# A change to a kernel

A Trainium2 kernel in Tile for eight cores. Each change is traced through the code before it is run; then its result is given, and at the end why.

## The inputs

From the reference program:

~~~python
kernel_name = 'mk_metaformer_d1_conv_nchw256_r2_1e14a9'
~~~

The reference program's inputs, by name, type and shape, before any split over the cores:

~~~text
x: bfloat16 [32, 128, 56, 56]
L0_conv_w: bfloat16 [128, 128, 3, 3]
L0_conv_b: bfloat16 [128]
L0_conv_gamma: bfloat16 [128]
L0_conv_beta: bfloat16 [128]
L0_ffn_attention_mask: bfloat16 [8, 1, 1, 2048]
L0_ffn_wr: bfloat16 [128, 1]
L0_ffn_br: bfloat16 [1]
L0_ffn_w1: bfloat16 [128, 512]
L0_ffn_b1: bfloat16 [512]
L0_ffn_w2: bfloat16 [512, 128]
L0_ffn_b2: bfloat16 [128]
~~~

## The kernel

This version passes the check below.

~~~python
import concourse.bass as bass
from concourse import mybir
from concourse.libnrt import PhysicalAddress, get_dma_mask_from_physical, logical_to_physical_core_id
BF = mybir.dt.bfloat16
F32 = mybir.dt.float32
I32 = mybir.dt.int32
ET = mybir.EngineType
AF = mybir.ActivationFunctionType
ALU = mybir.AluOpType
AX = mybir.AxisListType
NIMG = 4
HW = 56
N = HW * HW
ROWS = 8
CH = ROWS * HW
NCH = N // CH
TP = 112
NS = CH // TP
KK = N // 2 - 1
J = 16
NITER = 5
CHIP = [list(range(8))]
GROUPS = [(0, 2), (2, 4), (4, 6), (6, 7)]
PIECES = [[(0, 1), (1, 2), (2, 4)], [(0, 2), (2, 4)], [(0, 2), (2, 4)], [(0, 2), (2, 4)]]
def input_shard_spec():
    return {"x": (("core_a", "core_b", "hbm"), None, None, None)}
def rsqrt_seed(V, pool, y, x, tag):
    shp = list(x.shape)
    it = pool.tile(shp, I32, name=f"ni_{tag}")
    xh = pool.tile(shp, F32, name=f"nx_{tag}")
    V.tensor_scalar(it[:], x.bitcast(I32), 1, None, ALU.logical_shift_right)
    V.tensor_scalar(y.bitcast(I32), it[:], -1.0, float(0x5F3759DF), ALU.mult, ALU.add)
    V.tensor_scalar(xh[:], x, -0.5, None, ALU.mult)
    return xh
def rsqrt(V, pool, y, x, tag, steps):
    xh = rsqrt_seed(V, pool, y, x, tag)
    t = pool.tile(list(x.shape), F32, name=f"nt_{tag}")
    for _ in range(steps):
        V.tensor_tensor(t[:], y, y, ALU.mult)
        V.tensor_tensor(t[:], t[:], xh[:], ALU.mult)
        V.scalar_tensor_tensor(y, t[:], 1.5, y, ALU.add, ALU.mult)
def rsqrt_col(V, pool, y, x, tag, steps):
    xh = rsqrt_seed(V, pool, y, x, tag)
    t = pool.tile(list(x.shape), F32, name=f"nt_{tag}")
    for _ in range(steps):
        V.tensor_scalar(t[:], y, y, xh[:], ALU.mult, ALU.mult)
        V.scalar_tensor_tensor(y, t[:], 1.5, y, ALU.add, ALU.mult)
def kernel(tc, ins, outs):
    nc = tc.nc
    V, S, P, T = nc.vector, nc.scalar, nc.gpsimd, nc.tensor
    out = outs[0]
    xv = ins["x"].rearrange("b c h w -> b c (h w)")
    ov = out.rearrange("b c h w -> b c (h w)")
    with tc.sbuf_pool(name="keep", bufs=1) as keep:
        X = [keep.tile([128, N], BF, name=f"X{i}") for i in range(NIMG)]
        C = [keep.tile([128, N], BF, name=f"C{i}") for i in range(NIMG)]
        wraw = keep.tile([128, 128, 9], BF, name="wraw")
        nc.sync.dma_start(out=wraw[:], in_=ins["L0_conv_w"].rearrange("o i a b -> o i (a b)"))
        for a, b in [(0, 4), (4, 7)]:
            nc.scalar.dma_start(out=X[0][:, a * CH:b * CH], in_=xv[0][:, a * CH:b * CH])
        for i in range(1, NIMG):
            nc.sync.dma_start(out=X[i][:], in_=xv[i])
        w1 = keep.tile([128, 512], BF, name="w1")
        nc.sync.dma_start(out=w1[:], in_=ins["L0_ffn_w1"][:, :])
        w2 = keep.tile([128, 4, 128], BF, name="w2")
        nc.sync.dma_start(out=w2[:], in_=ins["L0_ffn_w2"].rearrange("(m p) d -> p m d", p=128))
        vecs = keep.tile([128, 8], BF, name="vecs")
        for k, nm in enumerate(["L0_conv_gamma", "L0_conv_beta", "L0_ffn_b2"]):
            nc.sync.dma_start(out=vecs[:, k:k + 1], in_=ins[nm].rearrange("(p o) -> p o", o=1))
        nc.sync.dma_start(out=vecs[:, 3:4], in_=ins["L0_ffn_wr"][:, :])
        nc.sync.dma_start(out=vecs[:, 4:8], in_=ins["L0_ffn_b1"].rearrange("(m p) -> p m", p=128))
        brb = keep.tile([1, 1], BF, name="brb")
        nc.sync.dma_start(out=brb[:], in_=ins["L0_ffn_br"].rearrange("(p o) -> p o", o=1))
        warm = keep.tile([128, 1], F32, name="warm")
        V.memset(warm[:], 0.0)
        S.activation(warm[:], warm[:], AF.Gelu_apprx_tanh)
        ident = keep.tile([128, 128], BF, name="ident")
        V.memset(ident[:], 1.0)
        P.affine_select(out=ident[:], in_=ident[:], pattern=[[-1, 128]], compare_op=ALU.is_equal, fill=0.0, base=0, channel_multiplier=1)
        cmat = keep.tile([128, 128], BF, name="cmat")
        V.tensor_scalar(cmat[:], ident[:], 1.0 / 128, None, ALU.subtract)
        ones = keep.tile([128, 128], BF, name="ones")
        onesf = keep.tile([128, 128], F32, name="onesf")
        mcol = keep.tile([128, 1], BF, name="mcol")
        m1 = keep.tile([128, 4, 32], F32, name="m1")
        jcol = keep.tile([128, 1], F32, name="jcol")
        vf = keep.tile([128, 8], F32, name="vf")
        wrc = keep.tile([128, NCH, 4, 32], BF, name="wrc")
        rb4 = [keep.tile([TP, NS, 4, 32], BF, name=f"rb4{i}") for i in range(2)]
        sta = keep.tile([128, 8, 2], F32, name="sta")
        smine = keep.tile([128, 2], F32, name="smine")
        stepc = keep.tile([128, NITER], F32, name="stepc")
        jstep = keep.tile([128, NITER], F32, name="jstep")
        lo0 = keep.tile([128, 1], F32, name="lo0")
        brc = keep.tile([128, 1], F32, name="brc")
        alpha = keep.tile([128, 1], F32, name="alpha")
        ag = keep.tile([128, 1], F32, name="ag")
        ha2 = keep.tile([128, 1], F32, name="ha2")
        na2 = keep.tile([128, 1], F32, name="na2")
        gm = keep.tile([128, J], F32, name="gm")
        sc = keep.tile([128, 1], F32, name="sc")
        bi = keep.tile([128, 1], F32, name="bi")
        with tc.sbuf_pool(name="p1", bufs=1) as p1, \
                tc.psum_pool(name="ps1", bufs=2) as ps1:
            pads = [p1.tile([128, HW + 2, HW + 2], BF, name=f"pad{i}") for i in range(NIMG)]
            for pad in pads:
                P.memset(pad[:, 0:HW + 2:HW + 1, :], 0.0)
                P.memset(pad[:, 1:HW + 1, 0:HW + 2:HW + 1], 0.0)
            wsum = p1.tile([128, 9], F32, name="wsum")
            V.tensor_reduce(wsum[:], wraw[:].rearrange("o i t -> o t i"), AX.X, ALU.add)
            V.tensor_scalar(wsum[:], wsum[:], 1.0 / 128, None, ALU.mult)
            wc = p1.tile([128, 9, 128], F32, name="wc")
            wsg = p1.tile([128, 9, 128], BF, name="wsg")
            wT = p1.tile([128, 9, 128], BF, name="wT")
            for a in range(0, 9, 3):
                V.tensor_tensor(wc[:, a:a + 3, :], wraw[:].rearrange("o i t -> o t i")[:, a:a + 3, :],
                                wsum[:, a:a + 3].unsqueeze(2).to_broadcast([128, 3, 128]), ALU.subtract)
                S.activation(wsg[:, a:a + 3, :], wc[:, a:a + 3, :], AF.Sign)
                pt = ps1.tile([128, 3, 128], BF, name="pm")
                for t in range(3):
                    T.transpose(pt[:, t, :], wsg[:, a + t, :], ident[:])
                V.tensor_copy(wT[:, a:a + 3, :], pt[:])
            stats = p1.tile([128, NIMG * NCH, 6], F32, name="stats")
            def center(i):
                for a, b in GROUPS:
                    pm = ps1.tile([128, 2, 512], F32, name="pm")
                    for k in range(a, b):
                        T.matmul(pm[:, k - a, 0:CH], cmat[:], X[i][:, k * CH:(k + 1) * CH], start=True, stop=True)
                    S.activation(pads[i][:, 1 + a * ROWS:1 + b * ROWS, 1:1 + HW].rearrange("p (g r) w -> p g r w", r=ROWS),
                                 pm[:, 0:b - a, 0:CH].rearrange("p g (r w) -> p g r w", w=HW), AF.Sign)
            def conv(i):
                pad = pads[i]
                for a, b in GROUPS:
                    pc = ps1.tile([128, 2, 512], F32, name="pc")
                    for t in range(9):
                        dy, dx = divmod(t, 3)
                        for k in range(a, b):
                            T.matmul(pc[:, k - a, 0:CH].rearrange("p (a b) -> p a b", b=HW), wT[:, t, :],
                                     pad[:, k * ROWS + dy:k * ROWS + dy + ROWS, dx:dx + HW], start=t == 0, stop=t == 8)
                    S.activation(C[i][:, a * CH:b * CH].rearrange("p (g n) -> p g n", n=CH), pc[:, 0:b - a, 0:CH], AF.Identity)
                    for k in range(a, b):
                        V.bn_stats(stats[:, i * NCH + k, :], pc[:, k - a, 0:CH])
            center(0)
            for i in range(NIMG):
                if i + 1 < NIMG:
                    center(i + 1)
                conv(i)
                if i == 0:
                    wa = p1.tile([128, 9, 128], F32, name="wa")
                    S.activation(wa[:], wc[:], AF.Abs)
                    V.tensor_scalar(wa[:], wa[:], 1.0, None, ALU.min, ALU.add, accum_out=alpha[:])
                    V.tensor_scalar(alpha[:], alpha[:], 1.0 / 1152, None, ALU.mult)
                    V.memset(ones[:], 1.0)
                    V.memset(onesf[:], 1.0)
                    V.memset(mcol[:], 1.0 / 128)
                    for r in rb4:
                        V.memset(r[:], 0.0)
                    V.memset(m1[:], 0.0)
                    mv4 = m1[:, :, 0:28].rearrange("p q (r c) -> p q r c", c=NCH)
                    V.memset(m1[:, :, 0:28], 1.0)
                    P.affine_select(out=mv4, in_=mv4, pattern=[[-32, 4], [-NCH, 4], [0, NCH]], compare_op=ALU.is_ge, fill=0.0, base=0, channel_multiplier=1)
                    V.tensor_reduce(jcol[:], mv4[:, :, :, 0], AX.XY, ALU.add)
                    P.affine_select(out=mv4, in_=mv4, pattern=[[32, 4], [NCH, 4], [0, NCH]], compare_op=ALU.is_ge, fill=0.0, base=NCH - 1, channel_multiplier=-1)
                    V.tensor_copy(gm[:].rearrange("p (q r) -> p q r", r=4), mv4[:, :, :, 0])
                    V.memset(wrc[:], 0.0)
                    V.tensor_scalar(ha2[:], alpha[:], alpha[:], 0.5, ALU.mult, ALU.mult)
                    V.tensor_scalar(na2[:], ha2[:], -2.0, None, ALU.mult)
                if i == 1:
                    V.tensor_copy(vf[:], vecs[:])
                    V.tensor_tensor(ag[:], alpha[:], vf[:, 0:1], ALU.mult)
                    for c in range(NCH):
                        V.tensor_copy(wrc[:, c, :, c:c + 3 * NCH + 1:NCH], vecs[:, 3:4].unsqueeze(2).to_broadcast([128, 4, 4]))
                    wr2 = p1.tile([128, 1], F32, name="wr2")
                    V.tensor_tensor(wr2[:], vf[:, 3:4], vf[:, 3:4], ALU.mult)
                    pw = ps1.tile([128, 2], F32, name="pm")
                    T.matmul(pw[:, 0:1], onesf[:], wr2[:], start=True, stop=True)
                    brf = p1.tile([1, 1], F32, name="brf")
                    V.tensor_copy(brf[:], brb[:])
                    T.matmul(pw[:, 1:2], onesf[0:1, :], brf[:], start=True, stop=True)
                    wn = p1.tile([128, 1], F32, name="wn")
                    V.tensor_copy(wn[:], pw[:, 0:1])
                    V.tensor_copy(brc[:], pw[:, 1:2])
                    rad = p1.tile([128, 1], F32, name="rad")
                    rsqrt_col(V, p1, rad[:], wn[:], "r", 3)
                    V.tensor_tensor(rad[:], rad[:], wn[:], ALU.mult)
                    V.tensor_scalar(rad[:], rad[:], 11.5, 1e-20, ALU.mult, ALU.add)
                    for k in range(NITER):
                        V.tensor_scalar(stepc[:, k:k + 1], rad[:], 2.0 / (J + 1) ** (k + 1), None, ALU.mult)
                    V.tensor_scalar(jstep[:], stepc[:], jcol[:], None, ALU.mult)
                    V.tensor_tensor(lo0[:], brc[:], rad[:], ALU.subtract)
            mv = p1.tile([128, 2], F32, name="mv")
            V.bn_aggr(mv[:], stats[:].rearrange("p a b -> p (a b)"))
            V.tensor_scalar(smine[:, 0:1], mv[:, 0:1], 0.125, None, ALU.mult)
            e2 = p1.tile([128, 1], F32, name="e2")
            V.scalar_tensor_tensor(e2[:], mv[:, 0:1], mv[:, 0:1], mv[:, 1:2], ALU.mult, ALU.add)
            V.tensor_scalar(smine[:, 1:2], e2[:], 0.125, None, ALU.mult)
        recv = {}
        for i in range(NIMG):
            for p, (a, b) in enumerate(PIECES[i]):
                w = (GROUPS[b - 1][1] - GROUPS[a][0]) * CH
                if i < 1:
                    recv[i, p] = [keep.tile([128, w], BF, name=f"rv{i}_{p}_{k}") for k in range(7)]
                else:
                    recv[i, p] = [nc.dram_tensor(f"rvd{i}_{p}_{k}", [128, w], BF) for k in range(7)]
        order = list(recv)
        flat = [b[:] for r in recv.values() for b in r]
        pid = nc.sync.partition_id()
        with tc.sbuf_pool(name="p2", bufs=2) as p2, \
                tc.psum_pool(name="ps2", bufs=2) as ps2, \
                tc.collective(replica_groups=CHIP, shared_outs=[sta[:]] + flat, sems=1 + len(recv)) as cc:
            cc.remote_dma_broadcast_einops(sta[:], smine[:], remote_sem=cc.sems[0], repeat="R p f -> S p R f")
            cc.wait_inc(cc.sems[0], 16, acquire=[sta[:]])
            tot = p2.tile([128, 2], F32, name="tot", bufs=1)
            V.tensor_reduce(tot[:], sta[:].rearrange("p r f -> p f r"), AX.X, ALU.add)
            nv = p2.tile([128, 1], F32, name="nv", bufs=1)
            V.scalar_tensor_tensor(nv[:], tot[:, 0:1], tot[:, 0:1], tot[:, 1:2], ALU.mult, ALU.subtract)
            ve0 = p2.tile([128, 1], F32, name="ve0", bufs=1)
            V.tensor_scalar(ve0[:], nv[:], na2[:], 1e-5, ALU.mult, ALU.add)
            it0 = p2.tile([128, 1], I32, name="it0", bufs=1)
            V.tensor_scalar(it0[:], ve0[:].bitcast(I32), 1, None, ALU.logical_shift_right)
            rs = p2.tile([128, 1], F32, name="rs", bufs=1)
            V.tensor_scalar(rs[:].bitcast(I32), it0[:], -1.0, float(0x5F3759DF), ALU.mult, ALU.add)
            xh0 = p2.tile([128, 1], F32, name="xh0", bufs=1)
            V.tensor_scalar(xh0[:], nv[:], ha2[:], -0.5e-5, ALU.mult, ALU.add)
            nm = p2.tile([128, 1], F32, name="nm", bufs=1)
            V.tensor_scalar(nm[:], tot[:, 0:1], -1.0, None, ALU.mult)
            t0 = p2.tile([128, 1], F32, name="t0", bufs=1)
            for _ in range(2):
                V.tensor_scalar(t0[:], rs[:], rs[:], xh0[:], ALU.mult, ALU.mult)
                V.scalar_tensor_tensor(rs[:], t0[:], 1.5, rs[:], ALU.add, ALU.mult)
            V.tensor_tensor(sc[:], rs[:], ag[:], ALU.mult)
            V.scalar_tensor_tensor(bi[:], sc[:], nm[:], vf[:, 1:2], ALU.mult, ALU.add)
            st = [dict() for _ in range(NIMG)]
            def Z(i, g):
                d = st[i]
                if "z" not in d:
                    d["z"] = p2.tile([128, N], BF, name="z")
                z, t = d["z"], C[i]
                a, b = GROUPS[g]
                s = slice(a * CH, b * CH)
                S.activation(z[:, s], C[i][:, s], AF.Relu, bias=bi[:], scale=sc[:])
                (V if i < 2 else P).tensor_tensor(t[:, s], z[:, s], X[i][:, s], ALU.add)
            def E(i, g):
                d = st[i]
                if "tcn" not in d:
                    d["tcn"] = p2.tile([128, N], BF, name="tcn")
                    d["pv"] = ps2.tile([TP, NCH, NS], F32, name="small", bufs=1)
                t, tcn, sq, pv = C[i], d["tcn"], d["z"], d["pv"]
                a, b = GROUPS[g]
                s = slice(a * CH, b * CH)
                pm = ps2.tile([128, 2, 512], F32, name="ph")
                for k in range(a, b):
                    T.matmul(pm[:, k - a, 0:CH], cmat[:], t[:, k * CH:(k + 1) * CH], start=True, stop=True)
                S.activation(tcn[:, s].rearrange("p (g n) -> p g n", n=CH), pm[:, 0:b - a, 0:CH], AF.Identity)
                (V if i == 0 else P).tensor_tensor(sq[:, s], tcn[:, s], tcn[:, s], ALU.mult)
                for k in range(a, b):
                    for c in range(NS):
                        o = k * CH + c * TP
                        T.matmul(pv[:, k, c:c + 1], sq[:, o:o + TP], mcol[:], start=True, stop=True)
            def R(i):
                d = st[i]
                ve = p2.tile([TP, NCH, NS], F32, name="ve")
                V.tensor_scalar(ve[:], d["pv"][:], 1e-5, None, ALU.add)
                rf = p2.tile([TP, NCH, NS], F32, name="rf")
                rsqrt(V, p2, rf[:], ve[:], "l", 2)
                rb = rb4[i % 2]
                V.tensor_copy(rb[:, :, :, 0:NCH], rf[:].rearrange("p c s -> p s c").unsqueeze(2).to_broadcast([TP, NS, 4, NCH]))
                prt = ps2.tile([128, NS, TP], BF, name="small", bufs=1)
                for s in range(NS):
                    T.transpose(prt[:, s, :], rb[:, s, :, :].rearrange("p a b -> p (a b)"), ident[0:TP, 0:TP])
                rt = p2.tile([128, CH], BF, name="rt")
                V.tensor_copy(rt[:], prt[:].rearrange("p a b -> p (a b)"))
                d["rt"] = rt
            def G(i):
                d = st[i]
                t, tcn, rt = C[i], d["tcn"], d["rt"]
                bc = p2.tile([128, N], BF, name="bc")
                tn = p2.tile([128, N], BF, name="tn")
                pw7 = ps2.tile([128, CH], F32, name="w7p", bufs=1)
                for c in range(NCH):
                    s = slice(c * CH, (c + 1) * CH)
                    V.stream_shuffle(bc[:, s].bitcast(I32), rt[:].bitcast(I32), [c] * 32)
                    V.tensor_tensor(tn[:, s], tcn[:, s], bc[:, s], ALU.mult)
                    T.matmul(pw7[:], wrc[:, c, :, :].rearrange("p a b -> p (a b)"), tn[:, s], start=c == 0, stop=c == NCH - 1)
                for a, b in GROUPS:
                    s = slice(a * CH, b * CH)
                    P.tensor_tensor(t[:, s], t[:, s], tn[:, s], ALU.add)
                w7 = p2.tile([128, CH], F32, name="w7")
                V.tensor_scalar(w7[:], pw7[:], brc[:], None, ALU.add)
                d["tn"], d["w7"] = tn, w7
            def B(i):
                d = st[i]
                w7 = d["w7"]
                lo = p2.tile([128, 1], F32, name="lo")
                thr = p2.tile([128, 1], F32, name="thr")
                base = p2.tile([128, 1], F32, name="base")
                junk = p2.tile([128, CH], BF, name="junk")
                cnt = p2.tile([128, 1], F32, name="cnt")
                num = p2.tile([128, 1], F32, name="num")
                fl = p2.tile([128, J], F32, name="fl")
                V.tensor_tensor(thr[:], lo0[:], jstep[:, 0:1], ALU.add)
                prev = lo0
                for it in range(NITER):
                    V.tensor_scalar(junk[:], w7[:], thr[:], None, ALU.is_ge, ALU.add, accum_out=cnt[:])
                    pj = ps2.tile([128, J], F32, name="small", bufs=1)
                    T.matmul(pj[:], cnt[:].to_broadcast([128, 128]), gm[:], start=True, stop=True)
                    if it + 1 < NITER:
                        V.tensor_tensor(base[:], prev[:], jstep[:, it + 1:it + 2], ALU.add)
                    V.tensor_scalar(fl[:], pj[:], float(KK), None, ALU.is_ge, ALU.add, accum_out=num[:])
                    if it + 1 < NITER:
                        V.scalar_tensor_tensor(thr[:], num[:], stepc[:, it:it + 1], base[:], ALU.mult, ALU.add)
                    V.scalar_tensor_tensor(lo[:], num[:], stepc[:, it:it + 1], prev[:], ALU.mult, ALU.add)
                    prev = lo
                g7 = p2.tile([128, CH], BF, name="g7")
                V.scalar_tensor_tensor(g7[:], w7[:], lo[:], w7[:], ALU.is_ge, ALU.mult)
                d["g7"] = g7
                d["gb"] = p2.tile([128, N], BF, name="gb")
            def F(i, g):
                d = st[i]
                tn, gb, t, o = d["tn"], d["gb"], C[i], X[i]
                a, b = GROUPS[g]
                h = p2.tile([128, 4, 2, CH], BF, name="h")
                for m in range(4):
                    ph = ps2.tile([128, 2, 512], F32, name="ph")
                    for k in range(a, b):
                        T.matmul(ph[:, k - a, 0:CH], w1[:, m * 128:(m + 1) * 128], tn[:, k * CH:(k + 1) * CH], start=True, stop=True)
                    S.activation(h[:, m, 0:b - a, :], ph[:, 0:b - a, 0:CH], AF.Gelu_apprx_tanh, bias=vf[:, 4 + m:5 + m])
                for k in range(a, b):
                    s = slice(k * CH, (k + 1) * CH)
                    py = ps2.tile([128, CH], F32, name="py")
                    for m in range(4):
                        T.matmul(py[:], w2[:, m, :], h[:, m, k - a, :], start=m == 0, stop=m == 3)
                    V.stream_shuffle(gb[:, s].bitcast(I32), d["g7"][:].bitcast(I32), [k] * 32)
                    yg = p2.tile([128, CH], BF, name="yg")
                    V.scalar_tensor_tensor(yg[:], py[:], vf[:, 2:3], gb[:, s], ALU.add, ALU.mult)
                    V.tensor_tensor(o[:, s], yg[:], t[:, s], ALU.add)
            def send(i, p):
                bufs = recv[i, p]
                sem = cc.sems[1 + order.index((i, p))]
                a, b = PIECES[i][p]
                src = X[i][:, GROUPS[a][0] * CH:GROUPS[b - 1][1] * CH]
                for arm in tc.SwitchCoreId([ET.Pool], n=512):
                    rank = arm.logical % 8
                    if rank == 0:
                        n = 0
                        for k in range(1, 8):
                            sp = logical_to_physical_core_id(arm.logical + k, arm.node_id_4)
                            n += bin(get_dma_mask_from_physical(sp, arm.pa.phys)).count("1")
                        cc.wait_inc(sem, n, acquire=[x[:] for x in bufs])
                        continue
                    d = logical_to_physical_core_id(arm.logical - rank, arm.node_id_4)
                    pa = PhysicalAddress.from_phys(d)
                    mask = get_dma_mask_from_physical(arm.pa.phys, d)
                    cc.remote_dma(bufs[rank - 1][:], src, remote_sem=sem, pid=pa.pnc, routing_id=pa.rid, dma_engine_mask=mask)
            def FF(i, groups):
                for g in groups:
                    F(i, g)
                    for p, (a, b) in enumerate(PIECES[i]):
                        if b == g + 1:
                            send(i, p)
            with tc.manual_schedule(engines={ET.Pool, ET.Activation}):
                Z(0, 0); Z(0, 1); E(0, 0); Z(0, 2); E(0, 1); Z(0, 3); E(0, 2); E(0, 3)
                R(0)
                for g in range(4):
                    Z(1, g)
                for g in range(4):
                    E(1, g)
                R(1)
                G(0); B(0)
                FF(0, [0, 1])
                for g in range(4):
                    Z(2, g)
                G(1); B(1)
                FF(0, [2, 3])
                for g in range(4):
                    E(2, g)
                R(2)
                FF(1, [0, 1])
                for g in range(4):
                    Z(3, g)
                G(2); B(2)
                FF(1, [2, 3])
                for g in range(4):
                    E(3, g)
                R(3)
                FF(2, [0, 1])
                G(3); B(3)
                FF(2, [2, 3])
                FF(3, [0, 1, 2, 3])
            for a in tc.Switch({ET.SP: pid}, n=8):
                if a == 0:
                    for i, p in order:
                        a, b = PIECES[i][p]
                        s = slice(GROUPS[a][0] * CH, GROUPS[b - 1][1] * CH)
                        nc.sync.dma_start(out=ov[i][:, s], in_=X[i][:, s])
                        for k in range(7):
                            nc.sync.dma_start(out=ov[4 * (k + 1) + i][:, s], in_=recv[i, p][k][:])
~~~

## The check

Each version is built for the chip and then run in the instruction-level simulator with its race detector on. The run must end, and the outputs must be finite and agree with the reference within bounds. A version can fail by a data race, a semaphore race, a deadlock, NaN or inf, wrong values, a read of memory that it has not written, or a refusal by the build. The simulator fills memory that was never written with NaN and refuses most reads of bytes that still belong to an earlier tile. Tile gives a tile its slot at its first write; tiles of one tag take their slots in the order in which the code first writes them, while other ready work may be reordered; a deadlock over slots is found when the kernel is built. The race detector takes semaphore waits and drains, with what follows from them, as order. Queue order serves between TensorE's matmuls and transposes, except in the row-tile case below; on another engine it does not order a compute instruction's write after an earlier compute instruction's read, whatever the distance. It also counts as data races, when nothing orders them, two engines on one PSUM bank and 32-partition quadrant, reads included; two matmuls from different row tiles of one tiling mode into one bank and quadrant; and two Pool instructions in which different Q7 cores both read or both write the same 16 partitions, the cores being counted from each operand's start partition. A wait on an engine's compute instruction covers its earlier compute instructions. Most reads of SBUF or PSUM bytes last written under another tensor's name are refused, padding included.

## Change 1, to the kernel above

~~~diff
--- before.py
+++ after.py
@@ -45,6 +45,66 @@
     for _ in range(steps):
         V.tensor_scalar(t[:], y, y, xh[:], ALU.mult, ALU.mult)
         V.scalar_tensor_tensor(y, t[:], 1.5, y, ALU.add, ALU.mult)
+class Plan:
+    LAT = {"A": 0.2, "V": 0.15, "P": 0.2, "T": 0.3}
+    def __init__(self, caps):
+        self.ops, self.caps, self.users = [], caps, {}
+    def op(self, eng, dur, due, fn, deps=(), bufs=()):
+        k = len(self.ops)
+        self.ops.append((eng, dur, due, fn, [d for d in deps if d is not None], bufs))
+        for b in bufs:
+            self.users[b] = self.users.get(b, 0) + 1
+        return k
+    def run(self):
+        ops, n = self.ops, len(self.ops)
+        end, free, order = {}, dict.fromkeys("AVPT", 0.0), []
+        left, allocs, gone, last = dict(self.users), {}, {}, {}
+        todo = sorted(range(n), key=lambda k: (ops[k][2], k))
+        t = 0.0
+        while todo:
+            nxt, started = 1e9, False
+            for k in todo:
+                eng, dur, due, fn, deps, bufs = ops[k]
+                if free[eng] > t:
+                    nxt = min(nxt, free[eng])
+                    continue
+                if any(d not in end for d in deps):
+                    continue
+                ready = max([end[d] + self.LAT[ops[d][0]] for d in deps], default=0.0)
+                new = [b for b in bufs if b not in last]
+                ok = True
+                for b in new:
+                    al = allocs.get(b[0], [])
+                    if len(al) >= self.caps[b[0]]:
+                        old = al[len(al) - self.caps[b[0]]]
+                        if old not in gone:
+                            ok = False
+                            break
+                        ready = max(ready, gone[old] + 0.2)
+                if not ok:
+                    continue
+                if ready > t:
+                    nxt = min(nxt, ready)
+                    continue
+                for b in new:
+                    allocs.setdefault(b[0], []).append(b)
+                    last[b] = 0.0
+                end[k] = free[eng] = t + dur
+                for b in bufs:
+                    left[b] -= 1
+                    last[b] = max(last[b], end[k])
+                    if not left[b]:
+                        gone[b] = last[b]
+                order.append(k)
+                todo.remove(k)
+                started = True
+                break
+            if not started:
+                assert nxt < 1e9, "the plan is stuck"
+                t = nxt
+        for k in order:
+            ops[k][3]()
+        return end
 def kernel(tc, ins, outs):
     nc = tc.nc
     V, S, P, T = nc.vector, nc.scalar, nc.gpsimd, nc.tensor
@@ -98,6 +158,9 @@
         ha2 = keep.tile([128, 1], F32, name="ha2")
         na2 = keep.tile([128, 1], F32, name="na2")
         gm = keep.tile([128, J], F32, name="gm")
+        STP = [[keep.tile([128, J + 1], F32, name=f"stp{i}{k}") for k in range(NITER + 1)] for i in range(NIMG)]
+        brow = keep.tile([1, 128], BF, name="brow")
+        orow = keep.tile([1, CH], BF, name="orow")
         sc = keep.tile([128, 1], F32, name="sc")
         bi = keep.tile([128, 1], F32, name="bi")
         with tc.sbuf_pool(name="p1", bufs=1) as p1, \
@@ -177,6 +240,8 @@
                     brf = p1.tile([1, 1], F32, name="brf")
                     V.tensor_copy(brf[:], brb[:])
                     T.matmul(pw[:, 1:2], onesf[0:1, :], brf[:], start=True, stop=True)
+                    V.tensor_copy(brow[:], brb[:].to_broadcast([1, 128]))
+                    V.memset(orow[:], 1.0)
                     wn = p1.tile([128, 1], F32, name="wn")
                     V.tensor_copy(wn[:], pw[:, 0:1])
                     V.tensor_copy(brc[:], pw[:, 1:2])
@@ -188,6 +253,10 @@
                         V.tensor_scalar(stepc[:, k:k + 1], rad[:], 2.0 / (J + 1) ** (k + 1), None, ALU.mult)
                     V.tensor_scalar(jstep[:], stepc[:], jcol[:], None, ALU.mult)
                     V.tensor_tensor(lo0[:], brc[:], rad[:], ALU.subtract)
+                    for st in STP:
+                        for k in range(NITER):
+                            V.tensor_copy(st[k][:, 0:J], stepc[:, k:k + 1].to_broadcast([128, J]))
+                        V.tensor_copy(st[0][:, J:J + 1], lo0[:])
             mv = p1.tile([128, 2], F32, name="mv")
             V.bn_aggr(mv[:], stats[:].rearrange("p a b -> p (a b)"))
             V.tensor_scalar(smine[:, 0:1], mv[:, 0:1], 0.125, None, ALU.mult)
@@ -230,110 +299,6 @@
                 V.scalar_tensor_tensor(rs[:], t0[:], 1.5, rs[:], ALU.add, ALU.mult)
             V.tensor_tensor(sc[:], rs[:], ag[:], ALU.mult)
             V.scalar_tensor_tensor(bi[:], sc[:], nm[:], vf[:, 1:2], ALU.mult, ALU.add)
-            st = [dict() for _ in range(NIMG)]
-            def Z(i, g):
-                d = st[i]
-                if "z" not in d:
-                    d["z"] = p2.tile([128, N], BF, name="z")
-                z, t = d["z"], C[i]
-                a, b = GROUPS[g]
-                s = slice(a * CH, b * CH)
-                S.activation(z[:, s], C[i][:, s], AF.Relu, bias=bi[:], scale=sc[:])
-                (V if i < 2 else P).tensor_tensor(t[:, s], z[:, s], X[i][:, s], ALU.add)
-            def E(i, g):
-                d = st[i]
-                if "tcn" not in d:
-                    d["tcn"] = p2.tile([128, N], BF, name="tcn")
-                    d["pv"] = ps2.tile([TP, NCH, NS], F32, name="small", bufs=1)
-                t, tcn, sq, pv = C[i], d["tcn"], d["z"], d["pv"]
-                a, b = GROUPS[g]
-                s = slice(a * CH, b * CH)
-                pm = ps2.tile([128, 2, 512], F32, name="ph")
-                for k in range(a, b):
-                    T.matmul(pm[:, k - a, 0:CH], cmat[:], t[:, k * CH:(k + 1) * CH], start=True, stop=True)
-                S.activation(tcn[:, s].rearrange("p (g n) -> p g n", n=CH), pm[:, 0:b - a, 0:CH], AF.Identity)
-                (V if i == 0 else P).tensor_tensor(sq[:, s], tcn[:, s], tcn[:, s], ALU.mult)
-                for k in range(a, b):
-                    for c in range(NS):
-                        o = k * CH + c * TP
-                        T.matmul(pv[:, k, c:c + 1], sq[:, o:o + TP], mcol[:], start=True, stop=True)
-            def R(i):
-                d = st[i]
-                ve = p2.tile([TP, NCH, NS], F32, name="ve")
-                V.tensor_scalar(ve[:], d["pv"][:], 1e-5, None, ALU.add)
-                rf = p2.tile([TP, NCH, NS], F32, name="rf")
-                rsqrt(V, p2, rf[:], ve[:], "l", 2)
-                rb = rb4[i % 2]
-                V.tensor_copy(rb[:, :, :, 0:NCH], rf[:].rearrange("p c s -> p s c").unsqueeze(2).to_broadcast([TP, NS, 4, NCH]))
-                prt = ps2.tile([128, NS, TP], BF, name="small", bufs=1)
-                for s in range(NS):
-                    T.transpose(prt[:, s, :], rb[:, s, :, :].rearrange("p a b -> p (a b)"), ident[0:TP, 0:TP])
-                rt = p2.tile([128, CH], BF, name="rt")
-                V.tensor_copy(rt[:], prt[:].rearrange("p a b -> p (a b)"))
-                d["rt"] = rt
-            def G(i):
-                d = st[i]
-                t, tcn, rt = C[i], d["tcn"], d["rt"]
-                bc = p2.tile([128, N], BF, name="bc")
-                tn = p2.tile([128, N], BF, name="tn")
-                pw7 = ps2.tile([128, CH], F32, name="w7p", bufs=1)
-                for c in range(NCH):
-                    s = slice(c * CH, (c + 1) * CH)
-                    V.stream_shuffle(bc[:, s].bitcast(I32), rt[:].bitcast(I32), [c] * 32)
-                    V.tensor_tensor(tn[:, s], tcn[:, s], bc[:, s], ALU.mult)
-                    T.matmul(pw7[:], wrc[:, c, :, :].rearrange("p a b -> p (a b)"), tn[:, s], start=c == 0, stop=c == NCH - 1)
-                for a, b in GROUPS:
-                    s = slice(a * CH, b * CH)
-                    P.tensor_tensor(t[:, s], t[:, s], tn[:, s], ALU.add)
-                w7 = p2.tile([128, CH], F32, name="w7")
-                V.tensor_scalar(w7[:], pw7[:], brc[:], None, ALU.add)
-                d["tn"], d["w7"] = tn, w7
-            def B(i):
-                d = st[i]
-                w7 = d["w7"]
-                lo = p2.tile([128, 1], F32, name="lo")
-                thr = p2.tile([128, 1], F32, name="thr")
-                base = p2.tile([128, 1], F32, name="base")
-                junk = p2.tile([128, CH], BF, name="junk")
-                cnt = p2.tile([128, 1], F32, name="cnt")
-                num = p2.tile([128, 1], F32, name="num")
-                fl = p2.tile([128, J], F32, name="fl")
-                V.tensor_tensor(thr[:], lo0[:], jstep[:, 0:1], ALU.add)
-                prev = lo0
-                for it in range(NITER):
-                    V.tensor_scalar(junk[:], w7[:], thr[:], None, ALU.is_ge, ALU.add, accum_out=cnt[:])
-                    pj = ps2.tile([128, J], F32, name="small", bufs=1)
-                    T.matmul(pj[:], cnt[:].to_broadcast([128, 128]), gm[:], start=True, stop=True)
-                    if it + 1 < NITER:
-                        V.tensor_tensor(base[:], prev[:], jstep[:, it + 1:it + 2], ALU.add)
-                    V.tensor_scalar(fl[:], pj[:], float(KK), None, ALU.is_ge, ALU.add, accum_out=num[:])
-                    if it + 1 < NITER:
-                        V.scalar_tensor_tensor(thr[:], num[:], stepc[:, it:it + 1], base[:], ALU.mult, ALU.add)
-                    V.scalar_tensor_tensor(lo[:], num[:], stepc[:, it:it + 1], prev[:], ALU.mult, ALU.add)
-                    prev = lo
-                g7 = p2.tile([128, CH], BF, name="g7")
-                V.scalar_tensor_tensor(g7[:], w7[:], lo[:], w7[:], ALU.is_ge, ALU.mult)
-                d["g7"] = g7
-                d["gb"] = p2.tile([128, N], BF, name="gb")
-            def F(i, g):
-                d = st[i]
-                tn, gb, t, o = d["tn"], d["gb"], C[i], X[i]
-                a, b = GROUPS[g]
-                h = p2.tile([128, 4, 2, CH], BF, name="h")
-                for m in range(4):
-                    ph = ps2.tile([128, 2, 512], F32, name="ph")
-                    for k in range(a, b):
-                        T.matmul(ph[:, k - a, 0:CH], w1[:, m * 128:(m + 1) * 128], tn[:, k * CH:(k + 1) * CH], start=True, stop=True)
-                    S.activation(h[:, m, 0:b - a, :], ph[:, 0:b - a, 0:CH], AF.Gelu_apprx_tanh, bias=vf[:, 4 + m:5 + m])
-                for k in range(a, b):
-                    s = slice(k * CH, (k + 1) * CH)
-                    py = ps2.tile([128, CH], F32, name="py")
-                    for m in range(4):
-                        T.matmul(py[:], w2[:, m, :], h[:, m, k - a, :], start=m == 0, stop=m == 3)
-                    V.stream_shuffle(gb[:, s].bitcast(I32), d["g7"][:].bitcast(I32), [k] * 32)
-                    yg = p2.tile([128, CH], BF, name="yg")
-                    V.scalar_tensor_tensor(yg[:], py[:], vf[:, 2:3], gb[:, s], ALU.add, ALU.mult)
-                    V.tensor_tensor(o[:, s], yg[:], t[:, s], ALU.add)
             def send(i, p):
                 bufs = recv[i, p]
                 sem = cc.sems[1 + order.index((i, p))]
@@ -352,41 +317,156 @@
                     pa = PhysicalAddress.from_phys(d)
                     mask = get_dma_mask_from_physical(arm.pa.phys, d)
                     cc.remote_dma(bufs[rank - 1][:], src, remote_sem=sem, pid=pa.pnc, routing_id=pa.rid, dma_engine_mask=mask)
-            def FF(i, groups):
-                for g in groups:
-                    F(i, g)
-                    for p, (a, b) in enumerate(PIECES[i]):
-                        if b == g + 1:
-                            send(i, p)
-            with tc.manual_schedule(engines={ET.Pool, ET.Activation}):
-                Z(0, 0); Z(0, 1); E(0, 0); Z(0, 2); E(0, 1); Z(0, 3); E(0, 2); E(0, 3)
-                R(0)
+            plan = Plan({"ph": 2, "py": 2, "w7p": 1, "small": 1, "z": 2, "tcn": 2, "tn": 2, "h": 3, "bc": 2, "gb": 2, "yg": 2})
+            op = plan.op
+            tiles = {}
+            def tile(pool, shape, dtype, tag, key, bufs):
+                if (tag, key) not in tiles:
+                    tiles[tag, key] = pool.tile(shape, dtype, name=tag, bufs=bufs)
+                return tiles[tag, key]
+            def sb(tag, key, shape, dtype=BF, bufs=NIMG):
+                return tile(p2, shape, dtype, tag, key, plan.caps.get(tag, bufs))
+            def ps(tag, key, shape, dtype=F32, bufs=2):
+                return tile(ps2, shape, dtype, tag, key, bufs)
+            def grp(g):
+                a, b = GROUPS[g]
+                return a, b, b - a, slice(a * CH, b * CH)
+            last_evac = None
+            for i in range(NIMG):
+                t, X_ = C[i], X[i]
+                D = 19.0 * i - (5.0 if i else 0.0)
+                zt = lambda i=i: sb("z", i, [128, N])
+                tc_ = lambda i=i: sb("tcn", i, [128, N])
+                tn_ = lambda i=i: sb("tn", i, [128, N])
+                pv_ = lambda i=i: ps("small", (i, 0), [TP, NCH, NS], bufs=1)
+                prt_ = lambda i=i: ps("small", (i, 1), [128, NS, TP], BF, bufs=1)
+                rt_ = lambda i=i: sb("rt", i, [128, CH])
+                w7_ = lambda i=i: ps("w7p", i, [128, 512], bufs=1)
+                adds = ("V", V, 0.55, 0.32) if i == 0 else ("P", P, 1.83, 0.98)
+                zs, ts, es, qs = [], [], [], []
                 for g in range(4):
-                    Z(1, g)
+                    a, b, w, s = grp(g)
+                    zs.append(op("A", 0.95 if w > 1 else 0.57, D + g, lambda s=s, i=i, zt=zt: S.activation(zt()[:, s], C[i][:, s], AF.Relu, bias=bi[:], scale=sc[:]),
+                                 deps=[last_evac], bufs=[("z", i)]))
+                    ts.append(op(adds[0], adds[2 if w > 1 else 3], D + 1 + g, lambda s=s, i=i, zt=zt, e=adds[1]: e.tensor_tensor(C[i][:, s], zt()[:, s], X[i][:, s], ALU.add),
+                                 deps=[zs[-1]], bufs=[("z", i)]))
                 for g in range(4):
-                    E(1, g)
-                R(1)
-                G(0); B(0)
-                FF(0, [0, 1])
+                    a, b, w, s = grp(g)
+                    def mm(i=i, g=g, a=a, b=b):
+                        pm = ps("ph", (i, "e", g), [128, 2, 512])
+                        for k in range(a, b):
+                            T.matmul(pm[:, k - a, 0:CH], cmat[:], C[i][:, k * CH:(k + 1) * CH], start=True, stop=True)
+                    def ev(i=i, g=g, w=w, s=s, tc_=tc_):
+                        S.activation(tc_()[:, s].rearrange("p (g n) -> p g n", n=CH), ps("ph", (i, "e", g), None)[:, 0:w, 0:CH], AF.Identity)
+                    e1 = op("T", 0.23 * w, D + 2 + g, mm, deps=[ts[g]], bufs=[("ph", (i, "e", g))])
+                    e2 = op("A", 0.8 if w > 1 else 0.42, D + 2 + g, ev, deps=[e1], bufs=[("ph", (i, "e", g)), ("tcn", i)])
+                    e3 = op(adds[0], adds[2 if w > 1 else 3], D + 3 + g, lambda s=s, zt=zt, tc_=tc_, e=adds[1]: e.tensor_tensor(zt()[:, s], tc_()[:, s], tc_()[:, s], ALU.mult),
+                            deps=[e2], bufs=[("z", i), ("tcn", i)])
+                    es.append(e2)
+                    def qq(a=a, b=b, pv_=pv_, zt=zt):
+                        for k in range(a, b):
+                            for c in range(NS):
+                                o = k * CH + c * TP
+                                T.matmul(pv_()[:, k, c:c + 1], zt()[:, o:o + TP], mcol[:], start=True, stop=True)
+                    qs.append(op("T", 0.11 * w, D + 4 + g, qq, deps=[e3], bufs=[("z", i), ("small", (i, 0))]))
+                last_evac = es[-1]
+                ve, y, it_, xh, tt = [sb(f"r{k}", i, [TP, NCH, NS], I32 if k == 2 else F32) for k in range(5)]
+                rb = rb4[i % 2]
+                chain = [lambda ve=ve, pv_=pv_: V.tensor_scalar(ve[:], pv_()[:], 1e-5, None, ALU.add),
+                         lambda ve=ve, it_=it_: V.tensor_scalar(it_[:], ve[:].bitcast(I32), 1, None, ALU.logical_shift_right),
+                         lambda ve=ve, xh=xh: V.tensor_scalar(xh[:], ve[:], -0.5, None, ALU.mult),
+                         lambda y=y, it_=it_: V.tensor_scalar(y[:].bitcast(I32), it_[:], -1.0, float(0x5F3759DF), ALU.mult, ALU.add)]
+                for _ in range(2):
+                    chain += [lambda y=y, tt=tt: V.tensor_tensor(tt[:], y[:], y[:], ALU.mult),
+                              lambda xh=xh, tt=tt: V.tensor_tensor(tt[:], tt[:], xh[:], ALU.mult),
+                              lambda y=y, tt=tt: V.scalar_tensor_tensor(y[:], tt[:], 1.5, y[:], ALU.add, ALU.mult)]
+                chain += [lambda y=y, rb=rb: V.tensor_copy(rb[:, :, :, 0:NCH], y[:].rearrange("p c s -> p s c").unsqueeze(2).to_broadcast([TP, NS, 4, NCH]))]
+                prev = None
+                for k, fn in enumerate(chain):
+                    prev = op("V", 0.1, D + 8, fn, deps=[prev] if prev is not None else qs, bufs=[("small", (i, 0))] if k == 0 else [])
+                def tr(rb=rb, prt_=prt_):
+                    for s in range(NS):
+                        T.transpose(prt_()[:, s, :], rb[:, s, :, :].rearrange("p a b -> p (a b)"), ident[0:TP, 0:TP])
+                r1 = op("T", 0.25, D + 8, tr, deps=[prev], bufs=[("small", (i, 1))])
+                r2 = op("V", 0.3, D + 9, lambda rt_=rt_, prt_=prt_: V.tensor_copy(rt_()[:], prt_()[:].rearrange("p a b -> p (a b)")), deps=[r1], bufs=[("small", (i, 1))])
+                gs, ws, us = [], [], []
                 for g in range(4):
-                    Z(2, g)
-                G(1); B(1)
-                FF(0, [2, 3])
+                    a, b, w, s = grp(g)
+                    bk = [("bc", (i, g))]
+                    bc_ = lambda i=i, g=g: sb("bc", (i, g), [128, 2, CH])
+                    sh = [op("V", 0.3, D + 9 + g, lambda c=c, a=a, bc_=bc_, rt_=rt_: V.stream_shuffle(bc_()[:, c - a, :].bitcast(I32), rt_()[:].bitcast(I32), [c] * 32),
+                             deps=[r2], bufs=bk) for c in range(a, b)]
+                    gs.append(op("V", 0.55 if w > 1 else 0.3, D + 9.5 + g, lambda s=s, w=w, bc_=bc_, tn_=tn_, tc_=tc_: V.tensor_tensor(tn_()[:, s], tc_()[:, s], bc_()[:, 0:w, :].rearrange("p a b -> p (a b)"), ALU.mult),
+                                 deps=sh, bufs=bk + [("tcn", i), ("tn", i)]))
+                    def ww(g=g, a=a, b=b, w7_=w7_, tn_=tn_):
+                        if g == 0:
+                            T.matmul(w7_()[:, 0:CH], brow[:], orow[:], start=True, stop=False)
+                        for c in range(a, b):
+                            T.matmul(w7_()[:, 0:CH], wrc[:, c, :, :].rearrange("p a b -> p (a b)"), tn_()[:, c * CH:(c + 1) * CH], start=False, stop=c == NCH - 1)
+                    ws.append(op("T", 0.23 * (w + (g == 0)), D + 10 + g, ww, deps=[gs[-1]], bufs=[("w7p", i), ("tn", i)]))
+                    ue = ("V", V, 0.55, 0.32) if i == 0 else ("P", P, 1.83, 0.98)
+                    us.append(op(ue[0], ue[2 if w > 1 else 3], D + 18 + 3 * g, lambda s=s, i=i, tn_=tn_, e=ue[1]: e.tensor_tensor(C[i][:, s], C[i][:, s], tn_()[:, s], ALU.add),
+                                 deps=[gs[-1], e1], bufs=[("tn", i)]))
+                stp = STP[i]
+                c0 = []
+                c0.append(op("V", 0.1, D + 13, lambda w7_=w7_: V.memset(w7_()[:, CH + J:CH + J + 1], 1e9), deps=ws, bufs=[("w7p", i)]))
+                w7s_ = lambda i=i: sb("w7s", i, [128, CH], F32)
+                prev = c0
+                for it in range(NITER):
+                    junk_ = sb("junk", 0, [128, CH], bufs=1)
+                    cnt = sb(f"cnt{it}", i, [128, 1], F32)
+                    fl = sb("fl", 0, [128, J + 1], F32, bufs=1)
+                    b1 = op("V", 0.6, D + 13 + 1.5 * it, lambda it=it, stp=stp, junk_=junk_, cnt=cnt, w7_=w7_: V.scalar_tensor_tensor(
+                        junk_[:], w7_()[:, 0:CH], stp[it][:, J:J + 1], jstep[:, it:it + 1].to_broadcast([128, CH]), ALU.subtract, ALU.is_ge, accum_out=cnt[:]),
+                        deps=prev + ws, bufs=[("w7p", i)])
+                    b2 = op("T", 0.1, D + 13 + 1.5 * it - 2, lambda cnt=cnt, w7_=w7_: T.matmul(w7_()[:, CH:CH + J], cnt[:].to_broadcast([128, 128]), gm[:], start=True, stop=True),
+                            deps=[b1], bufs=[("w7p", i)])
+                    b3 = op("V", 0.1, D + 13 + 1.5 * it, lambda it=it, stp=stp, fl=fl, w7_=w7_: V.scalar_tensor_tensor(
+                        fl[:], w7_()[:, CH:CH + J + 1], float(KK), stp[it][:], ALU.is_ge, ALU.mult, accum_out=stp[it + 1][:, J:J + 1]), deps=[b2], bufs=[("w7p", i)])
+                    prev = [b3]
+                    if it == 0:
+                        bw = op("V", 0.55, D + 20, lambda w7_=w7_, w7s_=w7s_: V.tensor_copy(w7s_()[:], w7_()[:, 0:CH]), deps=[b1], bufs=[("w7p", i)])
+                g7_ = lambda i=i: sb("g7", i, [128, CH])
+                bg = op("V", 0.6, D + 20, lambda stp=stp, g7_=g7_, w7s_=w7s_: V.scalar_tensor_tensor(g7_()[:], w7s_()[:], stp[NITER][:, J:J + 1], w7s_()[:], ALU.is_ge, ALU.mult),
+                        deps=prev + [bw])
+                fs = []
                 for g in range(4):
-                    E(2, g)
-                R(2)
-                FF(1, [0, 1])
-                for g in range(4):
-                    Z(3, g)
-                G(2); B(2)
-                FF(1, [2, 3])
-                for g in range(4):
-                    E(3, g)
-                R(3)
-                FF(2, [0, 1])
-                G(3); B(3)
-                FF(2, [2, 3])
-                FF(3, [0, 1, 2, 3])
+                    a, b, w, s = grp(g)
+                    hk = ("h", (i, g))
+                    h_ = lambda i=i, g=g: sb("h", (i, g), [128, 4, 2, CH])
+                    acts = []
+                    for m in range(4):
+                        pk = ("ph", (i, g, m))
+                        def f1(i=i, g=g, m=m, a=a, b=b, tn_=tn_):
+                            ph = ps("ph", (i, g, m), [128, 2, 512])
+                            for k in range(a, b):
+                                T.matmul(ph[:, k - a, 0:CH], w1[:, m * 128:(m + 1) * 128], tn_()[:, k * CH:(k + 1) * CH], start=True, stop=True)
+                        def ge(i=i, g=g, m=m, w=w, h_=h_):
+                            S.activation(h_()[:, m, 0:w, :], ps("ph", (i, g, m), None)[:, 0:w, 0:CH], AF.Gelu_apprx_tanh, bias=vf[:, 4 + m:5 + m])
+                        due = 19.0 * i + 13 + 4 * g + m
+                        p = op("T", 0.23 * w, due, f1, deps=[gs[g]], bufs=[pk, ("tn", i)])
+                        acts.append(op("A", 0.9 if w > 1 else 0.52, due, ge, deps=[p], bufs=[pk, hk]))
+                    gk, yk = ("gb", (i, g)), ("yg", (i, g))
+                    gb_ = lambda i=i, g=g: sb("gb", (i, g), [128, 2, CH])
+                    yg_ = lambda i=i, g=g: sb("yg", (i, g), [128, 2, CH])
+                    ys = []
+                    for k in range(a, b):
+                        due = 19.0 * i + 17 + 4 * g
+                        def f2(i=i, k=k, a=a, h_=h_):
+                            py = ps("py", (i, k), [128, CH])
+                            for m in range(4):
+                                T.matmul(py[:], w2[:, m, :], h_()[:, m, k - a, :], start=m == 0, stop=m == 3)
+                        p = op("T", 0.92, due, f2, deps=acts, bufs=[("py", (i, k)), hk])
+                        q = op("V", 0.3, due, lambda k=k, a=a, gb_=gb_, g7_=g7_: V.stream_shuffle(gb_()[:, k - a, :].bitcast(I32), g7_()[:].bitcast(I32), [k] * 32), deps=[bg], bufs=[gk])
+                        ys.append(op("V", 0.6, due, lambda i=i, k=k, a=a, gb_=gb_, yg_=yg_: V.scalar_tensor_tensor(
+                            yg_()[:, k - a, :], ps("py", (i, k), None)[:], vf[:, 2:3], gb_()[:, k - a, :], ALU.add, ALU.mult), deps=[p, q], bufs=[("py", (i, k)), gk, yk]))
+                    fs.append(op("V", 0.55 if w > 1 else 0.32, due, lambda i=i, s=s, w=w, yg_=yg_: V.tensor_tensor(
+                        X[i][:, s], yg_()[:, 0:w, :].rearrange("p a b -> p (a b)"), C[i][:, s], ALU.add), deps=ys + [us[g]], bufs=[yk]))
+                    for p, (x, z) in enumerate(PIECES[i]):
+                        if z == g + 1:
+                            op("P", 0.5, 0, lambda i=i, p=p: send(i, p), deps=fs[x:z])
+            with tc.manual_schedule(engines={ET.Pool, ET.Activation, ET.PE, ET.DVE}):
+                plan.run()
             for a in tc.Switch({ET.SP: pid}, n=8):
                 if a == 0:
                     for i, p in order:
~~~

### Trace

1. The hunks in order.
 - Hunk 1 adds `class Plan`, a Python list scheduler with no chip state.
 - Hunk 2 adds `STP` (4×6 tiles of [128,17] F32), `brow` [1,128] BF and `orow` [1,448] BF to `keep`.
 - Hunk 3 writes `brow` and `orow`.
 - Hunk 4 writes columns 0:16 of `STP[i][0..4]`, and column 16 of `STP[i][0]`.
 - Hunk 5 removes Z, E, R, G, B, F.
 - Hunk 6 replaces FF and the manual order by plan ops. `h` gets 3 slots; `bc`, `gb`, `yg` become [128,2,448] with 2 slots; `w7p` becomes [128,512] and also holds the count matmul. `manual_schedule` now covers PE and DVE. `send` and its semaphores stay.

2. Space. PSUM: `ph` 2×2 banks, `py` 2, `w7p` 1 (512×4 = 2048 B), `small` 1; total 8 of 8. SBUF `keep`: X and C 50176, image 0 receive tiles 7×448×2×7 = 43904, weights, constants and small tiles about 10.7 KB, `STP` 24×96 = 2304 if padded, `brow`/`orow` 1152; near 108.2 KB. `p2`: z, tcn, tn 37632; h 3×7168 = 21504; bc, gb, yg 10752; rt 3584; w7s 7168; g7 3584; junk 896; small tiles about 3.6 KB; near 88.7 KB. The sum is near 196,900 B. The Trainium skill's SBUF page leaves about 208 KiB = 212,992 B. It fits, with about 16 KB over.

3. Who writes `STP` before it is read? `fl[:], w7_()[:, CH:CH + J + 1], float(KK), stp[it][:]` reads 17 columns of `stp[0..4]`. Columns 0:16 come from the `V.tensor_copy(st[k][:, 0:J], ...)` loop. Column 16 of `stp[0]` is `lo0`; column 16 of `stp[it+1]` is the `accum_out` of round `it`. `stp[5]` is read at column 16 only, by `bg`. All are written.

4. The threshold arithmetic. In round 0, b1 counts `(w7 - lo0) >= jstep[:,0]`, equivalent to the old `w7 >= lo0 + jstep` apart from rounding. b2 sums the counts into columns 448..463. b3 compares 17 columns with KK = 1567; column 464 holds 1e9, so its flag is 1 and multiplies `lo`. The sum is `num*step + lo`, the old `lo` update. Round 2 uses `stp[2]`, round 4 writes `stp[5][:,16]`. The meaning rests on `accum_out` of `scalar_tensor_tensor` being an add; no printed line names that reduction, and the Trainium skill does not say. The two uses are written consistently for a sum.

5. Operands. b1 and b3 take one PSUM tensor input and one SBUF tensor input. The skill's PSUM page allows at most one PSUM tensor input, so both are legal. The memset into PSUM is F32. The accumulator outputs are F32, although `junk` is BF.

6. Does b2's `start=True` destroy w7 or the 1e9 column? The PSUM page says such a matmul clears bits over the bank, not data, and the w7 group is complete: b1 has `deps=prev + ws`, and b2 depends on b1. Columns 0:448 and 464 keep their data. No later matmul accumulates into that tile.

7. Could w7 accumulate before its start? Only `if g == 0` issues `brow`/`orow` with `start=True`. ww(0) to ww(3) have no mutual edge, only `deps=[gs[-1]]`. In the plan, DVE takes shuffles by due 9+g and products by 9.5+g; gs(0) needs chunks 0,1 and gs(1) chunks 2,3, shuffled later. Thus ww(0) is ready no later than ww(1), and has the lower due. `w7p` blocks both alike. PE is in the manual order, so this holds in the stream. The bias is exact because `brb` is BF. The old addition of `brc` is dropped from `w7`, so it is not counted twice.

8. The K=1 matmul and the K=128 matmuls meet in one bank: are they different row tiles of one mode? One spans the full array and the other a smaller tile, hence not two row tiles of one tiling mode; `pw` in the first phase mixes the same two shapes in a bank.

9. PE and DVE on the `w7p` bank. bw reads columns 0:448 and depends on b1 only, while b2 writes 448:464. The two touch disjoint columns of one bank and could collide. Tile's bank-level tracker serialises two engines on one bank within a tensor, whichever is traced first. bw is a listed user of `("w7p", i)`, so the next image's ww(0) comes after it.

10. Are all slot users listed? z: zs, ts, e3, qq. tcn: e2, e3, gs. tn: gs, ww, us, f1. small: qq and chain[0], then tr and r2. ph: e1/e2 and f1/ge. h: ge, f2. py: f2, ys. bc: sh, gs. gb: q, ys. yg: ys, fs. w7p: ww, c0, b1, b2, b3, bw. Each appears in `bufs`. A new buffer at the cap needs `old in gone`, so every old accessor is earlier in the emitted order. Untracked rt, w7s, g7, r0..r4 and cnt have 4 slots for 4 images; junk and fl are one tile each.

11. Can the greedy plan stick? Two `ph` slots might hold f1 results awaiting `h`, while open h tiles need more f1. f1 goes by due 19i+13+4g+m and gs come in g order, so four m of one group go before the next group. An h frees through f2, `py`, then ys with gb and bg; bg needs only w7p and V. For `small`, (1,0) may come before (0,1), but of the slots needs only z(1), tcn(1) and `ph`; (2,0) needs tcn(0) gone, thus r2(0). If shuffles of image 2 hold bc, gs(2) waits for tn(0), whose users f1(0), ww(0) and us(0) need no bc. No cycle appears.

12. In-place data. ts overwrites C after zs; e1 follows ts; us has `deps=[gs[-1], e1]`; fs has `ys + [us[g]]`. e3 overwrites z after e2, e1, ts. X is overwritten by fs well after ts. `rb4[0]` for image 2 follows qs(2), tcn(2), the release of tcn(0), hence r2(0). Values are in order; Tile supplies the waits from the traced order.

13. Closures. Loop values are bound as defaults (`it`, `stp`, `cnt`, `fl`, `k`, `a`, `h_`, `e`). `ps("ph", (i, "e", g), None)` runs after mm created the tile, by dependence. `it_` is k = 2 and I32. `deps` filters `None` only, so index 0 is kept.

14. Sends. `deps=fs[x:z]` covers the piece: image 0 gives fs[0:1], [1:2], [2:4]. Each key is sent once, with its own semaphore. Rank 0's Pool blocks in `wait_inc`, but after the opening broadcast no other core waits on rank 0. All ranks emit one order. No cycle.

15. Weighing. No definite fault was found. The riskiest access is `w7p` shared by the w7 values, the count matmul and the 1e9 column; `deps=prev + ws` and the bits-not-data clear close it. What remains is the reduction of `accum_out` in `scalar_tensor_tensor`, which would give wrong values or a refusal, and a stuck plan. The forecast is a pass.

Verdict before the run: it passes the check (chance of passing: 77 in 100).

### Result

The version passed the check.

## Why change 1 passed

A near version deadlocked:

~~~text
concourse.bass_interp.DeadlockException: Deadlock detected!
Tile stp0_737 (needed by I-782, InstTensorCopy from kernel.py::406) is waiting for a slot of tag 'stp0' (without tag= or offset=, a tile's tag is its name) of pool 'p2' (bufs=2); all of that tag's slots are held by stp0_703, stp0_721.
If the tiles on a line above must be live at the same time, raise bufs= for their tag or give some of them another tag.
Core 0, ins I-783, InstTensorCopy from kernel.py::406 deadlocked waiting for instruction I-782, InstTensorCopy from kernel.py::406 to start in instruction I-783
[cut]
~~~

From that version to this one (the hunks that bear on the fault; one other is left out):

~~~diff
--- before.py
+++ after.py
@@ -159,4 +159,5 @@
         na2 = keep.tile([128, 1], F32, name="na2")
         gm = keep.tile([128, J], F32, name="gm")
+        STP = [[keep.tile([128, J + 1], F32, name=f"stp{i}{k}") for k in range(NITER + 1)] for i in range(NIMG)]
         brow = keep.tile([1, 128], BF, name="brow")
         orow = keep.tile([1, CH], BF, name="orow")
@@ -253,4 +254,8 @@
                     V.tensor_scalar(jstep[:], stepc[:], jcol[:], None, ALU.mult)
                     V.tensor_tensor(lo0[:], brc[:], rad[:], ALU.subtract)
+                    for st in STP:
+                        for k in range(NITER):
+                            V.tensor_copy(st[k][:, 0:J], stepc[:, k:k + 1].to_broadcast([128, J]))
+                        V.tensor_copy(st[0][:, J:J + 1], lo0[:])
             mv = p1.tile([128, 2], F32, name="mv")
             V.bn_aggr(mv[:], stats[:].rearrange("p a b -> p (a b)"))
@@ -320,6 +325,6 @@
                     tiles[tag, key] = pool.tile(shape, dtype, name=tag, bufs=bufs)
                 return tiles[tag, key]
-            def sb(tag, key, shape, dtype=BF, bufs=2):
-                return tile(p2, shape, dtype, tag, key, bufs)
+            def sb(tag, key, shape, dtype=BF, bufs=NIMG):
+                return tile(p2, shape, dtype, tag, key, plan.caps.get(tag, bufs))
             def ps(tag, key, shape, dtype=F32, bufs=2):
                 return tile(ps2, shape, dtype, tag, key, bufs)
@@ -403,7 +408,6 @@
                     us.append(op(ue[0], ue[2 if w > 1 else 3], D + 18 + 3 * g, lambda s=s, i=i, tn_=tn_, e=ue[1]: e.tensor_tensor(C[i][:, s], C[i][:, s], tn_()[:, s], ALU.add),
                                  deps=[gs[-1], e1], bufs=[("tn", i)]))
-                stp = [sb(f"stp{k}", i, [128, J + 1]) if False else sb(f"stp{k}", i, [128, J + 1], F32) for k in range(NITER + 1)]
-                c0 = [op("V", 0.1, D + 8, lambda k=k, stp=stp: V.tensor_copy(stp[k][:, 0:J], stepc[:, k:k + 1].to_broadcast([128, J]))) for k in range(NITER)]
-                c0.append(op("V", 0.1, D + 8, lambda stp=stp: V.tensor_copy(stp[0][:, J:J + 1], lo0[:])))
+                stp = STP[i]
+                c0 = []
                 c0.append(op("V", 0.1, D + 13, lambda w7_=w7_: V.memset(w7_()[:, CH + J:CH + J + 1], 1e9), deps=ws, bufs=[("w7p", i)]))
                 w7s_ = lambda i=i: sb("w7s", i, [128, CH], F32)
~~~

The weak place is a tile whose slot use `Plan` does not model. `Plan` emits a fixed order, and `manual_schedule` holds DVE to it, so a write that needs a slot freed by a later DVE instruction blocks the queue for ever.

The near version did this. Its copies of `stepc` and `lo0` into `stp` were ops with neither `deps` nor `bufs`. `run` treats such an op as ready at time 0, so an idle DVE could take image 2's copies before images 0 and 1 had read theirs. `stp` came from `p2` with `bufs=2`. The message shows it: `stp0_737` waits for a slot of `stp0`, held by `stp0_703` and `stp0_721`. The message does not name the images, but the code gives them: `run` sorts by `due`, so these copies go to DVE in image order, and the third `stp0` tile is image 2's. The readers of the first two, b1 and b3, are DVE ops that wait for `ws`, so the plan puts them later.

The passing version removes the contest. `STP = [[keep.tile(...)` gives each of the 24 tiles its own name in `keep`; the copies of `stepc` and `lo0` run before the plan, and `c0` starts empty. `bufs=NIMG` gives four slots to per-image tags outside `plan.caps`, such as `rt` and `w7s`; capped tags are listed in their ops' `bufs`.

The rule, from the code and the message: under a fixed engine order, that order must respect a tag's reuse, or every tile must have a slot.

On a chip. No chip run of this version is shown, and a pass in the simulator leaves that open.

The trace in hindsight. The forecast was right. Step 10 decided it, with step 3: capped tags have all their users listed, untracked per-image tags have four slots, and `STP` is written before its reads.

Step 14 is false in "Rank 0's Pool blocks in `wait_inc`": by default `cc.wait_inc` executes nothing and holds no engine; this core's later accesses to the acquired buffers wait. Its finding of no cycle stands. Step 11 is too narrow in "bg needs only w7p and V": the chain to `bg` also runs through `ws`, which uses `tn`, and through the count matmuls on PE.

The pass settles two open doubts for the simulator: the add read into `accum_out` of `scalar_tensor_tensor` (steps 4 and 15 rested on a guess there), and the stuck plan of steps 11 and 15. Step 15 ranked `w7p` as the riskiest access; the near run shows that untracked slots were a real danger.

To carry over. When a change fixes an engine's order with a hand-made planner, check each rotating tile: either the planner lists all its users under the tag's true slot count, or the tag has a slot for every tile.
